# A change to a kernel

A Trainium2 kernel in raw Bass. Each change is traced through the code before it is run; then its result is given, and at the end why.

## The inputs

The reference program's inputs, by name, type and shape:

~~~text
x: float32 [32, 512, 256]
adj: int32 [512, 512]
L0_gnn_W1: float32 [256, 256]
L0_gnn_W2: float32 [256, 256]
L0_gnn_W3: float32 [256, 256]
L1_gnn_W: float32 [256, 256]
L1_gnn_a: float32 [128]
L2_gnn_Wq: float32 [256, 256]
L2_gnn_bq: float32 [256]
L2_gnn_Wk: float32 [256, 256]
L2_gnn_bk: float32 [256]
L2_gnn_Wv: float32 [256, 256]
L2_gnn_bv: float32 [256]
L2_gnn_Wo: float32 [256, 256]
L2_gnn_bo: float32 [256]
L2_gnn_gamma: float32 [256]
L2_gnn_beta: float32 [256]
L3_gnn_W: float32 [4, 256, 64]
L3_gnn_a: float32 [4, 128]
~~~

## The kernel

This version passes the check below. Parts that the changes do not touch are left out, as marked.

~~~python
import concourse.bass as bass
from concourse import mybir
from contextlib import ExitStack
def gnn_stack_kernel(nc, x, adj, W1, W2, W3, gat1_W, gat1_a, Wq, bq, Wk, bk, Wv, bv, Wo, bo,
# ... lines 5 to 14 stand in the diff
    NT = N // P
    KT = C // P
    H = gat3_W.shape[0]
    D = C // H
# ... lines 19 to 25 stand in the diff
    MASKED = -1e30
    LOWEST = -3e38
    QK_SCALE = float(D) ** -0.5
    ctx = ExitStack()
    with ctx:
        def sb(name, shape, dt=f32):
            return ctx.enter_context(nc.sbuf_tensor(name, shape, dt))
        ident = sb("ident", [P, P])
# ... lines 34 to 41 left out
        b_cols = sb("b_cols", [P, 3, KT])
        b_rows = sb("b_rows", [P, 3, C])
        row_any = sb("row_any", [P, NT])
        part_any = sb("part_any", [P, 1])
        all_any = sb("all_any", [1, 1])
        minus_one = sb("minus_one", [P, 1])
# ... lines 48 to 54 stand in the diff
        qT = sets("qT", [P, KT, N])
        qx = sets("qx", [P, NT, QE])
        vals = sets("vals", [P, NT, H * DV])
        pA = sets("pA", [P, NT, N])
        pB = sets("pB", [P, NT, N])
        stats = sets("stats", [P, NT, 6])
        mv = sets("mv", [P, NT, 2])
        rstd = sets("rstd", [P, NT])
        nb = sets("nb", [P, NT])
        rowmax = sets("rowmax", [P, H, NT])
        negmax = sets("negmax", [P, H, NT])
# ... lines 66 to 79 stand in the diff
        elu_b = [[qT[s][:, p, :].rearrange("p (t d) -> p t d", t=NT) for p in range(2)] for s in range(SETS)]
        gat_p = [[pA[s], pB[s]] for s in range(SETS)]
        gat_r = [[qT[s][:, 0, :], qT[s][:, 1, :], hT[s][:, 0, :], hT[s][:, 1, :]] for s in range(SETS)]
        r_dram = {g: [nc.dram_tensor(f"r_dram{g}_{s}", [H * NT, P], f32).ap() for s in range(SETS)] for g in (1, 3)}
        prob2 = [[pA[s], pB[s], pX[0], pX[1]] for s in range(SETS)]
        probT2 = [[pX[2], pA[s], pB[s], pX[2]] for s in range(SETS)]
# ... lines 86 to 91 left out
        ps = ctx.enter_context(nc.psum_tensor("ps", [P, 8, 512], f32))
        def sem(name):
            return ctx.enter_context(nc.semaphore(name))
# ... lines 95 to 101 left out
        setup_ok = sem("setup_ok")
# ... lines 103 to 105 left out
        BANK = {
            "T0": 6, "U": 2, "V0": 6, "E0": 0, "E1": 1, "E2": 4, "E3": 2, "PT0": 1, "PT1": 5, "PT2": 4,
            "PT3": 7, "A": 2, "T1": 0, "Q1.0": 4, "Q1.1": 6, "d1": 2, "bc1": 6, "RT1": 5, "G1.0": 0,
            "G1.1": 4, "G1.2": 1, "G1.3": 5, "T2": 0, "QT": 6, "KT": 0, "V2": 2, "S0.0": 6, "S0.1": 4,
            "S0.2": 6, "S0.3": 4, "S1.0": 0, "S1.1": 6, "S1.2": 0, "S1.3": 2, "PT0.0": 1, "PT0.1": 4,
            "PT0.2": 7, "PT0.3": 3, "PT1.0": 7, "PT1.1": 3, "PT1.2": 2, "PT1.3": 0, "RB0": 3,
            "G2.0": 2, "PT2.0": 4, "PT2.1": 6, "PT2.2": 5, "PT2.3": 1, "PT3.0": 7, "PT3.1": 6,
            "PT3.2": 0, "PT3.3": 5, "RB1": 1, "G2.1": 5, "WO": 2, "T3": 4, "Q3.0": 2, "Q3.1": 6,
            "d3": 6, "bc3": 6, "RT3": 4, "G3.0": 3, "G3.1": 5, "G3.2": 1, "G3.3": 7,
        }
# ... lines 116 to 122 stand in the diff
                t = self.c // SETS
                return t * per + k if self.i is None else self.i * per + (t * per + k)
        class Signal:
            def __init__(self, name, per=1):
                self.per, self.sem = per, sem(name)
            def wait(self, eng, w, k=1):
                if w is not None:
                    eng.wait_ge(self.sem, w.count(self.per, k))
            def wait_apart(self, eng, w, k=1):
                self.wait(eng, w, k)
                eng.sem_inc(waits_done, 1)
        def per_norm(name, per=1, norms=(0, 1, 2, 3, "in")):
            return {n: Signal(f"{name}_{n}", per) for n in norms}
# ... lines 136 to 146 stand in the diff
        hT_ready = per_norm("hT_ready", 1, LAYERS)
        uTp_ready = Signal("uTp_ready")
# ... lines 149 to 162 left out
        agg0_norm = Signal("agg0_norm", NT)
        x1_ready = Signal("x1_ready", 2)
# ... lines 165 to 173 stand in the diff
        gvals_ready = per_gat("gvals_ready", H)
        rT_ready = per_gat("rT_ready")
        rT_out = per_gat("rT_out")
        r_written = per_gat("r_written", 16)
        r_loaded = per_gat("r_loaded", 32)
# ... lines 179 to 196 left out
        v2_ready = Signal("v2_ready")
        s2_ready = [Signal(f"s2_ready{p}", NT) for p in range(2)]
# ... lines 199 to 211 stand in the diff
        inv_ready = Signal("inv_ready", 2)
        agg2_ready = Signal("agg2_ready", 2)
        oT_ready = Signal("oT_ready", 2)
        wop_ready = Signal("wop_ready")
        o_ready = Signal("o_ready")
# ... lines 217 to 232 stand in the diff
            return ap.rearrange("(t p) n -> p t n", p=P)
        CONST_DMAS = [
            (w3[:, :, :], rows(W3)),
            (wgat[:, 0, :, 0:C], rows(gat1_W)),
            *[(wgat[:, 1, k, 0:C].rearrange("p (h d) -> p h d", h=H),
# ... lines 238 to 250 left out
        def rows_in(bank):
            return ps[:, bank:bank + 2, :].rearrange("p b (t c) -> p (b t) c", c=C)
        def slots(eng, first, slot):
            first(Work(0))
            for n in range(1, B + 2):
                slot(*[Work(n - d) if 0 <= n - d < B else None for d in range(SETS + 1)])
# ... lines 257 to 264 stand in the diff
                s, n = w.s, w.count(1, 0)
                if w.i is not None:
                    n = sp.snap(n)
                xg_ready[3].wait(sp, w, 2)
                sp.dma_start(out_dram[n], xc[s][:, :, :]).then_inc(x_stored[s], 16)
            def load_next(w):
                x1_ready.wait(sp, w, 2)
                load(w)
            def spread(w, g):
# ... lines 274 to 276 left out
                rT_out[g].wait(sp, w)
                sp.dma_start(rows_dram, growT[s][:, :]).then_inc(r_written[g].sem, 16)
                r_written[g].wait(sp, w, 16)
# ... lines 280 to 295 stand in the diff
                sp.dma_start(w12[:, k, :, :], rows(src)).then_inc(w12_in, 16)
            sp.dma_start(adj_i[:, :, :], rows(adj)).then_inc(adj_in, 16)
            for dst, src in CONST_DMAS:
# ... lines 299 to 308 stand in the diff
        def _(pool):
            nc.gpsimd.memset(ident[:, :], 0.0).then_inc(ident_ok, 1)
            nc.gpsimd.memset(minus_half[:, :], -0.5).then_inc(ident_ok, 1)
            pool.wait_ge(ident_ok, 2)
            nc.gpsimd.affine_select(out=ident[:, :], in_=ident[:, :], compare_op=ALU.not_equal,
                                    fill=1.0, base=0, pattern=[[-1, P]],
                                    channel_multiplier=1).then_inc(ident_ok, 1)
            def deviation(w, norm):
                if w is None:
                    return
# ... lines 319 to 326 stand in the diff
                if w is None:
                    return
                s = w.s
                values = vals[s][:, :, :].rearrange("p t (h e) -> p t h e", h=H)
                gval_ready[g].wait(pool, w, 2)
                for h in range(H):
                    last = nc.gpsimd.tensor_tensor(
                        values[:, :, h, 0:D], qx[s][:, :, h * D:(h + 1) * D],
                        gval[s][:, 0, :, h:h + 1].broadcast_to([P, NT, D]), ALU.mult)
# ... lines 336 to 341 stand in the diff
                s = w.s
                elu_r[g].wait(pool, w, p + 1)
                nc.gpsimd.tensor_tensor(elu_a[s][p], elu_a[s][p], xc[s][:, :, p * 2 * D:(p + 1) * 2 * D],
                                        ALU.add).then_inc(xr_ready[g].sem, 1)
            def residual0(w, half):
                if w is None:
                    return
                s, t = w.s, slice(2 * half, 2 * half + 2)
# ... lines 350 to 356 stand in the diff
                    return
                s = w.s
                hn_ready[2].wait(pool, w, NT)
                nc.gpsimd.tensor_tensor(
                    xc[s][:, :, :], xc[s][:, :, :],
                    b_rows[:, 2, :].unsqueeze(1).broadcast_to([P, NT, C]), ALU.add).then_inc(xb_ready.sem, 1)
            def residual2(w):
# ... lines 364 to 366 left out
                xb_ready.wait(pool, w)
# ... lines 368 to 391 stand in the diff
        def _(act):
            def normalised(w, norm, t):
# ... lines 394 to 402 stand in the diff
                                     scale=rstd[s][:, t:t + 1]).then_inc(hn_ready[norm].sem, 1)
            def h_transposed(w, layer):
# ... lines 405 to 408 left out
                nc.scalar.copy(hT[w.s][:, :, :], ps[:, bank:bank + 2, :]).then_inc(hT_ready[layer].sem, 1)
            def u_out(w):
# ... lines 411 to 413 left out
                nc.scalar.copy(qT[w.s][:, :, :], ps[:, BANK["U"]:BANK["U"] + 2, :]).then_inc(uT_ready.sem, 1)
            def v_out(w, layer):
# ... lines 416 to 418 left out
                nc.scalar.copy(vals[w.s][:, :, 0:C], rows_in(BANK[f"V{layer}"])).then_inc(
# ... lines 420 to 429 left out
            def weights_out0(w, t):
                if w is None:
                    return
                pT0p_ready.wait(act, w, t + 1)
                nc.scalar.copy(pB[w.s][:, t, :], ps[:, BANK[f"PT{t}"], :]).then_inc(pT0_act.sem, 1)
# ... lines 435 to 443 left out
            def q_out(w, g, half):
# ... lines 445 to 448 left out
                nc.scalar.copy(qx[w.s][:, 2 * half:2 * half + 2, :], ps[:, bank:bank + 2, 0:QE]).then_inc(
                    qx_ready[g].sem, 1)
            def gat_row_exp(w, g):
# ... lines 452 to 454 left out
                gexp_ready[g].wait(act, w, 3)
# ... lines 456 to 465 left out
            def elu_relu(w, g, p):
                if w is None:
                    return
                s = w.s
                z = hn[s][:, :, p * 2 * D:(p + 1) * 2 * D]
                gnorm[g].wait(act, w, 2 * p + 2)
                nc.scalar.activation(elu_a[s][p], z, ACT.Relu).then_inc(elu_r[g].sem, 1)
# ... lines 473 to 479 left out
            def elu_exp(w, g, p):
                if w is None:
                    return
                s = w.s
                elu_m[g].wait(act, w, p + 1)
                nc.scalar.activation(elu_b[s][p], elu_b[s][p], ACT.Exp, scale=-1.0).then_inc(elu_e[g].sem, 1)
# ... lines 486 to 494 left out
            def exp2(w, h, t):
                if w is None:
                    return
                s, row = w.s, prob2[w.s][h][:, t, :]
                if t == 0:
                    shift2.wait(act, w, h // 2 + 1)
                nc.scalar.activation(row, row, ACT.Exp, bias=negmax[s][:, h, t:t + 1], scale=QK_SCALE,
                                     accum_out=rowsum[s][:, h, t:t + 1]).then_inc(p2_ready[h].sem, 1)
            def weights_out2(w, h, t):
                if w is None:
# ... lines 505 to 520 stand in the diff
                rinv2.wait(act, w, p + 1)
                nc.scalar.copy(kT[w.s][:, p, :].rearrange("p (t h d) -> p t h d", t=NT, h=2),
                               rinv[w.s][:, 2 * p:2 * p + 2, :].rearrange("p h t -> p t h").unsqueeze(3)
                               .broadcast_to([P, NT, 2, D])).then_inc(invc_ready.sem, 1)
            def inverse_out(w, p):
# ... lines 526 to 528 left out
                nc.scalar.copy(kT[w.s][:, p, :], ps[:, BANK[f"RB{p}"], :]).then_inc(inv_ready.sem, 1)
            def slot(a, b, c, d):
# ... lines 531 to 539 left out
                exp0(a, 3); weights_out0(a, 2); normalised(b, 2, 3); gat_row_exp(c, 3); gat_exp(c, 3)
                h_transposed(b, 2); relu0(a, 0); relu0(a, 1); relu0(a, 2); relu0(a, 3)
                biased_out(b, "QT", 0); biased_out(b, "QT", 1); biased_out(b, "KT", 0)
                biased_out(b, "KT", 1); normalised(a, 1, 0); normalised(a, 1, 1); normalised(a, 1, 2)
# ... lines 544 to 552 stand in the diff
                nc.scalar.activation(act_probe[:, :], minus_half[:, 0:1], ACT.Exp)
                normalised(a, 0, 0); normalised(a, 0, 1); normalised(a, 0, 2); normalised(a, 0, 3)
                h_transposed(a, 0); u_out(a); exp0(a, 0); exp0(a, 1); weights_out0(a, 0); v_out(a, 0)
                exp0(a, 2); exp0(a, 3); weights_out0(a, 2); relu0(a, 0); relu0(a, 1); relu0(a, 2)
# ... lines 557 to 559 left out
                act.wait_ge(setup_ok, SETUP)
            slots(act, first, slot)
        @block.vector
        def _(dve):
            def statistics(w, norm):
# ... lines 565 to 573 stand in the diff
                    {1: x1_ready, 2: xg_ready[1], 3: x2_ready}[norm].wait(dve, w, 1 if norm == 3 else 2)
                for t in range(NT):
                    last = nc.vector.bn_stats(stats[s][:, t, :], src[:, t, :])
                last.then_inc(stats_ok[norm].sem, 1)
            def mean_and_variance(w, norm):
# ... lines 579 to 581 left out
                stats_ok[norm].wait_apart(dve, w, 1)
                for t in range(NT):
                    last = nc.vector.bn_aggr(mv[s][:, t, :], stats[s][:, t, :])
                last.then_inc(mv_ready[norm].sem, 1)
            def shift_of_norm(w, norm):
# ... lines 587 to 593 stand in the diff
            def masked_max0(w, t):
# ... lines 595 to 602 left out
            def lrelu0(w, t):
                if w is None:
                    return
                row = pA[w.s][:, t, :]
                masked0.wait(dve, w, t + 1)
                nc.vector.scalar_tensor_tensor(out=row, in0=row, scalar=SLOPE, in1=row,
                                               op0=ALU.mult, op1=ALU.max).then_inc(lrelu_ready.sem, 1)
# ... lines 610 to 620 left out
            def weights_out0(w, t):
                if w is None:
                    return
                pT0p_ready.wait(dve, w, t + 1)
                nc.vector.tensor_copy(pB[w.s][:, t, :], ps[:, BANK[f"PT{t}"], :]).then_inc(pT0_dve.sem, 1)
# ... lines 626 to 630 left out
            def gat_max_t(w, g):
                if w is None:
                    return
                s = w.s
# ... lines 635 to 651 stand in the diff
                                        ALU.subtract).then_inc(gexp_ready[g].sem, 1)
                gexp_ready[g].wait(dve, w, 1)
                nc.vector.tensor_scalar(gexp[s][:, 1, :, :], gexp[s][:, 1, :, :], -(1 - SLOPE), 0.0,
                                        ALU.mult, ALU.min).then_inc(gexp_ready[g].sem, 1)
            def gat_rows_out(w, g):
                if w is None:
                    return
                rT_ready[g].wait(dve, w)
                nc.vector.tensor_copy(growT[w.s][:, :], ps[0:H * NT, BANK[f"RT{g}"], 0:P]).then_inc(rT_out[g].sem, 1)
            def gat_weights(w, g, h, *ts):
# ... lines 662 to 680 left out
            def gat_norm(w, g, h):
                if w is None:
                    return
                s = w.s
                agg = ps[:, BANK[f"G{g}.{h}"], 0:NT * DV].rearrange("p (t e) -> p t e", t=NT)
                gagg_ready[g].wait(dve, w, h + 1)
                nc.vector.reciprocal(rinv[s][:, h, :], agg[:, :, D]).then_inc(grinv[g].sem, 1)
                grinv[g].wait(dve, w, h + 1)
                nc.vector.tensor_tensor(
                    hn[s][:, :, h * D:(h + 1) * D], agg[:, :, 0:D],
                    rinv[s][:, h, :].unsqueeze(2).broadcast_to([P, NT, D]), ALU.mult).then_inc(gnorm[g].sem, 1)
            def gat_out(w, g, p):
# ... lines 693 to 697 left out
                nc.vector.scalar_tensor_tensor(
                    out=xc[s][:, :, p * 2 * D:(p + 1) * 2 * D], in0=elu_b[s][p], scalar=minus_one[:, 0:1],
                    in1=elu_a[s][p], op0=ALU.add, op1=ALU.add).then_inc(xg_ready[g].sem, 1)
            def masked_max2(w, p, t, hh):
                if w is None:
                    return
                s, h = w.s, 2 * p + hh
                if hh == 0:
                    s2_ready[p].wait_apart(dve, w, t + 1)
                nc.vector.tensor_tensor_reduce(
                    out=prob2[s][h][:, t, :], in0=ps[:, BANK[f"S{p}.{t}"] + hh, :], in1=mask_nz[:, t, :],
                    scale=1.0, scalar=LOWEST, op0=ALU.add, op1=ALU.max,
                    accum_out=rowmax[s][:, h, t:t + 1]).then_inc(masked2[p].sem, 1)
            def softmax_shift2(w, p):
# ... lines 712 to 714 left out
                masked2[p].wait(dve, w, 2 * NT)
                nc.vector.tensor_scalar(negmax[s][:, hs, :], rowmax[s][:, hs, :],
                                        -QK_SCALE, None, ALU.mult).then_inc(shift2.sem, 1)
            def weights_out2(w, h, t):
                if w is None:
# ... lines 720 to 742 stand in the diff
                s = w.s
                p2_ready[2 * p].wait(dve, w, NT)
                p2_ready[2 * p + 1].wait(dve, w, NT)
                hs = slice(2 * p, 2 * p + 2)
                nc.vector.reciprocal(rinv[s][:, hs, :], rowsum[s][:, hs, :]).then_inc(rinv2.sem, 1)
# ... lines 748 to 754 left out
            def o_out(w):
# ... lines 756 to 758 left out
                nc.vector.tensor_tensor(hn[w.s][:, :, :], rows_in(BANK["WO"]),
                                        b_rows[:, 0, :].unsqueeze(1).broadcast_to([P, NT, C]),
                                        ALU.add).then_inc(o_ready.sem, 1)
# ... lines 762 to 768 left out
            def slot(a, b, c, d):
                statistics(a, 0); inverse_sums2(c, 1); weights_out2(c, 2, 3); weights_out2(c, 3, 0)
                weights_out2(c, 3, 2); mean_and_variance(a, 0); gat_weights(b, 1, 0, 0, 1, 2, 3)
                norm2(c, 0); gat_weights(b, 1, 1, 0); shift_of_norm(a, 0); norm2(c, 1)
                gat_weights(b, 1, 1, 1, 2, 3); gat_weights(b, 1, 2, 0, 1, 2); o_out(c); statistics(c, "in")
                mean_and_variance(c, "in"); gat_weights(b, 1, 2, 3); gat_norm(b, 1, 0)
                gat_weights(b, 1, 3, 0); shift_of_norm(c, "in"); gat_weights(b, 1, 3, 1, 2, 3)
                gat_norm(b, 1, 1); times_gamma(c); gat_norm(b, 1, 2); statistics(c, 3); masked_max0(a, 0)
# ... lines 777 to 783 stand in the diff
                masked_max2(b, 1, 0, 1); gat_weights(c, 3, 0, 1, 2); masked_max2(b, 0, 1, 0)
                masked_max2(b, 0, 1, 1); masked_max2(b, 0, 2, 0); masked_max2(b, 0, 2, 1)
# ... lines 786 to 797 stand in the diff
                nc.vector.tensor_copy(w12T[:, :, :, :].rearrange("p a k c -> p (a k) c"),
                                      ps[:, 0:4, 0:C]).then_inc(setup_ok, 1)
# ... lines 800 to 804 left out
            def product_out():
                dve.wait_ge(setup_pe, 2)
                nc.vector.tensor_copy(wA[:, :, :], ps[:, 4:6, 0:C]).then_inc(setup_ok, 1)
                dve.wait_ge(masks_ok, 2)
            def gat_vectors(g, side):
                dve.wait_ge(bias_in, BIASES)
                dve.wait_ge(consts_in, CONSTS)
                for k in range(KT):
# ... lines 813 to 820 left out
                    nc.vector.reduce_sum(wgat[:, g, k, C + side * H:C + (side + 1) * H],
                                         wa_tmp[:, side, k, :, :], AX.X).then_inc(wa_ok, 1)
            def neighbours():
# ... lines 824 to 826 left out
                nc.vector.reduce_max(row_any[:, :], mask_nz[:, :, :], AX.X).then_inc(poison_ok, 1)
                dve.wait_ge(poison_ok, 1)
                nc.vector.tensor_reduce(part_any[:, :], row_any[:, :], AX.X, ALU.min).then_inc(poison_ok, 1)
            def adjacency_out():
                dve.wait_ge(setup_pe, 3)
                nc.vector.tensor_copy(adjT[:, :, :], ps[:, 0:4, :]).then_inc(setup_ok, 1)
            def bias_out():
                dve.wait_ge(setup_pe, 4)
                nc.vector.tensor_tensor(b_rows[:, 0, :], ps[:, 4, 0:C], b_rows[:, 0, :],
                                        ALU.add).then_inc(setup_ok, 1)
            def least_neighbours():
                dve.wait_ge(setup_pe, 5)
                nc.vector.tensor_reduce(all_any[:, :], ps[0:1, 5, 0:P], AX.X, ALU.min).then_inc(setup_ok, 1)
            def second_vectors(w):
                if w is None or w.c != 1:
                    return
                gat_vectors(1, 0)
                gat_vectors(1, 1)
            def poison():
# ... lines 846 to 849 left out
                nc.vector.tensor_scalar(minus_one[:, :], minus_one[:, :], -1.0, None,
                                        ALU.add).then_inc(setup_ok, 1)
            def first(a):
                statistics(a, 0); mean_and_variance(a, 0); shift_of_norm(a, 0); factors_out(); masks()
                product_out(); masked_max0(a, 0); masked_max0(a, 1); masked_max0(a, 2); lrelu0(a, 0)
                masked_max0(a, 3); softmax_shift0(a); lrelu0(a, 1); lrelu0(a, 2); lrelu0(a, 3)
# ... lines 856 to 862 stand in the diff
        def _(pe):
            def transposed(w, layer, t):
                if w is None:
                    return
                s, bank = w.s, BANK[f"T{layer}"]
                hn_ready[layer].wait(pe, w, t + 1)
                for k in range(KT):
                    last = nc.tensor.transpose(ps[:, bank + k, t * P:(t + 1) * P],
                                               hn[s][:, t, k * P:(k + 1) * P], ident[:, :])
                if t == NT - 1:
                    last.then_inc(hTp_ready[layer].sem, 1)
# ... lines 874 to 914 left out
            def weights_transposed0(w, t):
                if w is None:
                    return
                p0_ready.wait(pe, w, t + 1)
                for j in range(NT):
                    last = nc.tensor.transpose(ps[:, BANK[f"PT{t}"], j * P:(j + 1) * P],
                                               pA[w.s][:, t, j * P:(j + 1) * P], ident[:, :])
                last.then_inc(pT0p_ready.sem, 1)
            def aggregate0(w, t):
                if w is None:
                    return
                s = w.s
                if t == 0:
                    v0_ready.wait(pe, w)
                (pT0_act if t % 2 == 0 else pT0_dve).wait(pe, w, t // 2 + 1)
                for j in range(NT):
                    last = nc.tensor.matmul(rows_in(BANK["A"])[:, t, :], pB[s][:, t, j * P:(j + 1) * P],
                                            vals[s][:, j, 0:C], start=(j == 0), stop=(j == NT - 1))
                if t == NT - 1:
                    last.then_inc(agg0_ready.sem, 1)
            def q_rows(w, g, t):
# ... lines 936 to 938 left out
                    hT_ready[g].wait(pe, w)
# ... lines 940 to 956 stand in the diff
                grow_ready[g].wait(pe, w)
                nc.tensor.transpose(ps[0:H * NT, BANK[f"RT{g}"], 0:P], grow[w.s][:, :, :].rearrange("p h t -> p (h t)"),
                                    ident[:, :]).then_inc(rT_ready[g].sem, 1)
# ... lines 960 to 966 left out
            def gat_aggregate(w, g, h):
# ... lines 968 to 1003 left out
            def weights_transposed2(w, h, t):
                if w is None:
                    return
                p2_ready[h].wait(pe, w, t + 1)
                for j in range(NT):
                    last = nc.tensor.transpose(ps[:, BANK[f"PT{h}.{t}"], j * P:(j + 1) * P],
                                               prob2[w.s][h][:, t, j * P:(j + 1) * P], ident[:, :])
                last.then_inc(pT2p_ready[h].sem, 1)
# ... lines 1012 to 1019 left out
            def aggregate2(w, p):
# ... lines 1021 to 1025 left out
                for h in (2 * p, 2 * p + 1):
                    pT2_act[h].wait(pe, w, 2)
                    pT2_dve[h].wait(pe, w, 2)
# ... lines 1029 to 1045 left out
            def slot(a, b, c, d):
# ... lines 1047 to 1049 left out
                gnorm[3].wait(pe, d, 4); weights_transposed2(c, 3, 0); weights_transposed2(c, 2, 2)
                weights_transposed2(c, 2, 3); weights_transposed2(c, 3, 1); weights_transposed2(c, 3, 2)
                pT2_act[2].wait(pe, c, 2); weights_transposed2(c, 3, 3); inverse_spread(c, 0)
                pT2_dve[2].wait(pe, c, 2); inverse_spread(c, 1); aggregate2(c, 1); gat_aggregate(b, 1, 0)
# ... lines 1054 to 1068 left out
                weights_transposed0(a, 0)
                if a is None:
# ... lines 1071 to 1078 stand in the diff
                agg0_norm.wait(pe, a, 4); v_rows(b, 2, 0); scores2(b, 0, 0); scores2(b, 1, 0)
                rT_out[3].wait(pe, c); scores2(b, 0, 1)
                masked2[0].wait(pe, b, 2); scores2(b, 0, 2); v_rows(b, 2, 1)
                masked2[1].wait(pe, b, 2); transposed(a, 1, 0); v_rows(b, 2, 2); transposed(a, 1, 1)
                v_rows(b, 2, 3); transposed(a, 1, 2)
                masked2[0].wait(pe, b, 4); scores2(b, 0, 3)
                masked2[0].wait(pe, b, 6); scores2(b, 1, 1); transposed(a, 1, 3)
# ... lines 1086 to 1088 left out
                gat_aggregate(c, 3, 0)
                masked2[0].wait(pe, b, 8); q_rows(a, 1, 0); scores2(b, 1, 2)
                gnorm[3].wait(pe, c, 1); scores2(b, 1, 3); q_rows(a, 1, 1)
                masked2[1].wait(pe, b, 4); q_rows(a, 1, 2)
                masked2[1].wait(pe, b, 6); weights_transposed2(b, 0, 0); q_rows(a, 1, 3)
# ... lines 1094 to 1104 stand in the diff
                pT2_act[0].wait(pe, b, 2)
                if a is None and b is None:
                    idle_turns(BANK["G3.3"], 9)
                gat_aggregate(c, 3, 3)
# ... lines 1109 to 1117 left out
            def product():
                pe.wait_ge(setup_ok, 1)
# ... lines 1120 to 1124 left out
                pe.wait_ge(setup_ok, 2)
# ... lines 1126 to 1138 left out
            def poison():
                pe.wait_ge(poison_ok, 2)
                nc.tensor.transpose(ps[0:1, 5, 0:P], part_any[:, 0:1], ident[:, :]).then_inc(setup_pe, 1)
                pe.wait_ge(setup_ok, 4)
                nc.tensor.transpose(ps[:, 5, 0:1], all_any[0:1, 0:1].broadcast_to([1, P]),
                                    ident[0:1, 0:1]).then_inc(setup_pe, 1)
            def first(a):
# ... lines 1146 to 1149 left out
                weights_transposed0(a, 0); weights_transposed0(a, 1); v0_ready.wait(pe, a); aggregate0(a, 0)
                weights_transposed0(a, 2); weights_transposed0(a, 3); aggregate0(a, 1); aggregate0(a, 2)
                pT0_dve.wait(pe, a, 2); aggregate0(a, 3); agg0_norm.wait(pe, a, 4); masked0.wait(pe, a, 1)
                pT0_act.wait(pe, a, 1); pT0_dve.wait(pe, a, 1); pT0_act.wait(pe, a, 2); adjacency()
                bias_row(); poison(); agg0_norm.wait(pe, a, 4); idle_turns(6, 23); pe.wait_ge(setup_ok, 6)
# ... lines 1155 to 1162 stand in the diff
        "L2_gnn_bq", "L2_gnn_Wk", "L2_gnn_bk", "L2_gnn_Wv", "L2_gnn_bv", "L2_gnn_Wo", "L2_gnn_bo",
        "L2_gnn_gamma", "L2_gnn_beta", "L3_gnn_W", "L3_gnn_a"]
# ... lines 1165 to 1179 left out
~~~

## The check

Each version is built for the chip and then run in the instruction-level simulator with its race detector on. The run must end, and the outputs must be finite and agree with the reference within bounds. A version can fail by a data race, a semaphore race, a deadlock, NaN or inf, wrong values, a read of memory that it has not written, or a refusal by the build. The simulator fills memory that was never written with NaN and refuses most reads of bytes that still belong to an earlier tile.

## Change 1, to the kernel above

~~~diff
--- before.py
+++ after.py
@@ -5,10 +5,10 @@
                      gamma, beta, gat3_W, gat3_a, out):
     f32 = mybir.dt.float32
     i32 = mybir.dt.int32
-    u16 = mybir.dt.uint16
     ALU = mybir.AluOpType
     ACT = mybir.ActivationFunctionType
     AX = mybir.AxisListType
+    REDUCE = bass.bass_isa.ReduceOp
     P = 128
     HALF = P // 2
     B, N, C = x.shape
@@ -19,7 +19,6 @@
     QE = C + 2 * H
     DV = D + 1
     SETS = 3
-    X_SETS = 2
     ROUNDS = (B - 2) // SETS
     EPS = 1e-5
     SLOPE = 0.2
@@ -48,7 +47,7 @@
         act_probe = sb("act_probe", [P, 1])
         def sets(name, shape):
             return [sb(f"{name}{s}", shape) for s in range(SETS)]
-        x_in = [sb(f"x_in{s}", [P, NT, C]) for s in range(X_SETS)]
+        x_in = sets("x_in", [P, NT, C])
         xc = sets("xc", [P, NT, C])
         hn = sets("hn", [P, NT, C])
         hT = sets("hT", [P, KT, N])
@@ -66,14 +65,12 @@
         rowsum = sets("rowsum", [P, H, NT])
         rinv = sets("rinv", [P, H, NT])
         dm = sets("dm", [P, H])
-        dmax = sets("dmax", [H, 1])
+        dtop = sets("dtop", [P, H])
         gexp = sets("gexp", [P, 2, NT, H])
         gval = sets("gval", [P, 2, NT, H])
         grow = sets("grow", [P, H, NT])
         growT = sets("growT", [H * NT, P])
         pX = [sb(f"pX{n}", [P, NT, N]) for n in range(3)]
-        SPLIT = ((1, 0), (1, 1))
-        halves = {ht: sb(f"halves{ht[0]}_{ht[1]}", [P, 2, N], u16) for ht in SPLIT}
         kT = [qx[s][:, :, :].rearrange("p t c -> p (t c)")[:, 0:KT * N].rearrange("p (k n) -> p k n", k=KT)
               for s in range(SETS)]
         elu_a = [[qx[s][:, :, p * 2 * D:(p + 1) * 2 * D] for p in range(2)] for s in range(SETS)]
@@ -116,7 +113,7 @@
         SETUP = 6
         class Work:
             def __init__(self, c, i=None):
-                self.c, self.i, self.s, self.x = c, i, c % SETS, c % X_SETS
+                self.c, self.i, self.s = c, i, c % SETS
             def count(self, per, k):
                 return self.c * per + k if self.i is None else self.i * (SETS * per) + (self.c * per + k)
             def turn(self, per, k):
@@ -136,11 +133,12 @@
         def per_gat(name, per=1):
             return {g: Signal(f"{name}_{g}", per) for g in (1, 3)}
         LAYERS = (0, 1, 2, 3)
-        x_loaded = [sem(f"x_loaded{s}") for s in range(X_SETS)]
+        x_loaded = [sem(f"x_loaded{s}") for s in range(SETS)]
         x_stored = [sem(f"x_stored{s}") for s in range(SETS)]
         stats_ok = per_norm("stats_ok")
         mv_ready = per_norm("mv_ready")
-        rstd_ready = per_norm("rstd_ready", 2)
+        var_eps = per_norm("var_eps")
+        rstd_ready = per_norm("rstd_ready")
         nb_ready = per_norm("nb_ready")
         hn_ready = per_norm("hn_ready", NT)
         hTp_ready = per_norm("hTp_ready", 1, LAYERS)
@@ -165,9 +163,7 @@
         qp_ready = per_gat("qp_ready", 2)
         qx_ready = per_gat("qx_ready", 2)
         dm_ready = per_gat("dm_ready")
-        dT_ready = per_gat("dT_ready")
-        dmax_ready = per_gat("dmax_ready")
-        dmax_bc = per_gat("dmax_bc")
+        dtop_ready = per_gat("dtop_ready")
         gexp_ready = per_gat("gexp_ready", 3)
         grow_ready = per_gat("grow_ready")
         gval_ready = per_gat("gval_ready", 2)
@@ -199,13 +195,9 @@
         masked2 = [Signal(f"masked2_{p}", 2 * NT) for p in range(2)]
         shift2 = Signal("shift2", 2)
         p2_ready = [Signal(f"p2_ready{h}", NT) for h in range(H)]
-        pT2p_ready = [Signal(f"pT2p_ready{h}", NT - sum(g == h for g, _ in SPLIT)) for h in range(H)]
-        def turns(h, t):
-            return sum((h, u) not in SPLIT for u in range(t + 1))
+        pT2p_ready = [Signal(f"pT2p_ready{h}", NT) for h in range(H)]
         pT2_act = [Signal(f"pT2_act{h}", NT // 2) for h in range(H)]
         pT2_dve = [Signal(f"pT2_dve{h}", NT // 2) for h in range(H)]
-        halves_ready = {ht: Signal(f"halves_ready{ht[0]}_{ht[1]}") for ht in SPLIT}
-        halvesT_in = {ht: Signal(f"halvesT_in{ht[0]}_{ht[1]}", 16) for ht in SPLIT}
         rinv2 = Signal("rinv2", 2)
         invc_ready = Signal("invc_ready", 2)
         invp_ready = Signal("invp_ready", 2)
@@ -217,16 +209,6 @@
         xb_ready = Signal("xb_ready")
         og_ready = Signal("og_ready")
         x2_ready = Signal("x2_ready")
-        def words(w, h, t):
-            return prob2[w.s][h][:, t, :].bitcast(u16)
-        def split_of(w, h, t):
-            return words(w, h, t).rearrange("p (n q) -> p q n", q=2)
-        def turned(w, h, t):
-            return words(w, h, t).rearrange("p (b n) -> p b n", n=P)
-        def turned_flat(w, h, t):
-            return words(w, h, t).rearrange("p (q n) -> p q n", q=2)
-        def joined(w, h, t):
-            return probT2[w.s][h][:, t, :].bitcast(u16).rearrange("p (n q) -> p q n", q=2)
         x_dram = x.rearrange("b (t p) c -> b p t c", p=P)
         out_dram = out.rearrange("b (t p) c -> b p t c", p=P)
         def rows(ap):
@@ -257,8 +239,11 @@
         block = ctx.enter_context(nc.Block())
         @block.sync
         def _(sp):
-            def load(w, ahead=X_SETS):
-                sp.dma_start(x_in[w.x][:, :, :], x_dram[w.c + ahead]).then_inc(x_loaded[w.x], 16)
+            def load(w, ahead=SETS):
+                s, n = w.s, w.count(1, ahead)
+                if w.i is not None:
+                    n = sp.snap(n)
+                sp.dma_start(x_in[s][:, :, :], x_dram[n]).then_inc(x_loaded[s], 16)
             def store(w):
                 if w is None:
                     return
@@ -280,16 +265,9 @@
                 for dst, first in ((qT[s], 0), (hT[s], 2)):
                     src = rows_dram.rearrange("(o h t) p -> o h (t p)", o=1, h=H)[:, first:first + 2, :]
                     sp.dma_start(dst[:, :, :], src.broadcast_to([P, 2, N])).then_inc(r_loaded[g].sem, 16)
-            def turn_halves(w, h, t):
-                if w is None:
-                    return
-                halves_ready[h, t].wait(sp, w)
-                sp.dma_start_transpose(turned(w, h, t), halves[h, t][:, :, :].rearrange("p q n -> p (q n)")).then_inc(
-                    halvesT_in[h, t].sem, 16)
             def slot(a, b, c, more=True):
                 if more:
                     load_next(a)
-                turn_halves(b, 1, 0); turn_halves(b, 1, 1)
                 spread(a, 1); store(c); spread(b, 3)
             load(Work(0), 0)
             for k, src in enumerate((W1, W2)):
@@ -299,10 +277,10 @@
                 sp.dma_start(dst, src).then_inc(consts_in, 16)
             for s in range(SETS):
                 sp.sem_inc(x_stored[s], 16)
-                if 0 < s < X_SETS:
+                if s > 0:
                     load(Work(s), 0)
             for n in range(B + 2):
-                slot(*[Work(n - d) if 0 <= n - d < B else None for d in range(SETS)], more=n + X_SETS < B)
+                slot(*[Work(n - d) if 0 <= n - d < B else None for d in range(SETS)], more=n + SETS < B)
             for s in range(SETS):
                 sp.wait_ge(x_stored[s], 16 * (1 + len(range(s, B, SETS))))
         @block.gpsimd
@@ -319,8 +297,8 @@
                 s = w.s
                 mv_ready[norm].wait_apart(pool, w, 1)
                 nc.gpsimd.tensor_scalar(rstd[s][:, :], mv[s][:, :, 1], EPS, None,
-                                        ALU.add).then_inc(rstd_ready[norm].sem, 1)
-                rstd_ready[norm].wait(pool, w, 1)
+                                        ALU.add).then_inc(var_eps[norm].sem, 1)
+                var_eps[norm].wait(pool, w)
                 nc.gpsimd.tensor_tensor(rstd[s][:, :], rstd[s][:, :], minus_half[:, :],
                                         ALU.pow).then_inc(rstd_ready[norm].sem, 1)
             def gat_values(w, g):
@@ -336,6 +314,12 @@
                     if h == 0:
                         last = nc.gpsimd.tensor_copy(values[:, :, :, D], gval[s][:, 0, :, :])
                     last.then_inc(gvals_ready[g].sem, 1)
+            def gat_top(w, g):
+                if w is None:
+                    return
+                dm_ready[g].wait(pool, w)
+                nc.gpsimd.partition_all_reduce(dtop[w.s][:, :], dm[w.s][:, :], P, REDUCE.max).then_inc(
+                    dtop_ready[g].sem, 1)
             def gat_residual(w, g, p):
                 if w is None:
                     return
@@ -350,7 +334,7 @@
                 if half == 0:
                     pool.wait_ge(x_stored[s], w.turn(16, 16))
                 agg0_norm.wait(pool, w, 2 * half + 2)
-                nc.gpsimd.tensor_tensor(xc[s][:, t, :], x_in[w.x][:, t, :], hn[s][:, t, :],
+                nc.gpsimd.tensor_tensor(xc[s][:, t, :], x_in[s][:, t, :], hn[s][:, t, :],
                                         ALU.add).then_inc(x1_ready.sem, 1)
             def plus_beta(w):
                 if w is None:
@@ -368,24 +352,17 @@
                 og_ready.wait(pool, w)
                 nc.gpsimd.tensor_tensor(xc[s][:, :, :], xc[s][:, :, :], hn[s][:, :, :],
                                         ALU.add).then_inc(x2_ready.sem, 1)
-            def split_halves(w, h, t):
-                if w is None:
-                    return
-                p2_ready[h].wait(pool, w, t + 1)
-                if w.c:
-                    halvesT_in[h, t].wait(pool, Work(w.c - 1), 16)
-                nc.gpsimd.tensor_copy(halves[h, t][:, :, :], split_of(w, h, t)).then_inc(halves_ready[h, t].sem, 1)
             def slot(a, b, c, d):
                 gat_values(b, 1); deviation(a, 0); deviation(c, "in"); residual2(c); gat_residual(b, 1, 0)
-                deviation(c, 3); gat_residual(b, 1, 1); deviation(b, 2); plus_beta(b); residual0(a, 0)
-                residual0(a, 1); gat_values(c, 3); deviation(a, 1)
-                split_halves(b, 1, 1); gat_residual(c, 3, 0); gat_residual(c, 3, 1)
+                deviation(c, 3); gat_residual(b, 1, 1); deviation(b, 2); plus_beta(b); gat_top(c, 3)
+                residual0(a, 0); residual0(a, 1); gat_values(c, 3); deviation(a, 1); gat_top(a, 1); gat_residual(c, 3, 0)
+                gat_residual(c, 3, 1)
             def load_biases():
                 for dst, src in BIAS_DMAS:
                     pool.dma_start(dst, src, allow_slow_non_contiguous=True).then_inc(bias_in, 16)
             def first(a):
                 pool.wait_ge(ident_ok, 3)
-                deviation(a, 0); load_biases(); residual0(a, 0); residual0(a, 1); deviation(a, 1)
+                deviation(a, 0); load_biases(); residual0(a, 0); residual0(a, 1); deviation(a, 1); gat_top(a, 1)
                 pool.wait_ge(bias_in, BIASES)
             slots(pool, first, slot)
         @block.scalar
@@ -394,9 +371,9 @@
                 if w is None:
                     return
                 s = w.s
-                src = x_in[w.x] if norm == 0 else hn[s] if norm == "in" else xc[s]
+                src = {0: x_in, "in": hn}.get(norm, xc)[s]
                 if t == 0:
-                    rstd_ready[norm].wait(act, w, 2)
+                    rstd_ready[norm].wait(act, w)
                     nb_ready[norm].wait(act, w)
                 nc.scalar.activation(hn[s][:, t, :], src[:, t, :], ACT.Identity if norm == "in" else ACT.Relu,
                                      bias=nb[s][:, t:t + 1],
@@ -505,16 +482,8 @@
                     return
                 if h == 3 and t == 1:
                     agg2_ready.wait(act, w, 1)
-                if h == 2 and t == 0:
-                    pT2_dve[1].wait(act, w, 1)
-                pT2p_ready[h].wait(act, w, turns(h, t))
+                pT2p_ready[h].wait(act, w, t + 1)
                 nc.scalar.copy(probT2[w.s][h][:, t, :], ps[:, BANK[f"PT{h}.{t}"], :]).then_inc(pT2_act[h].sem, 1)
-            def join_halves(w, h, t):
-                if w is None:
-                    return
-                halvesT_in[h, t].wait(act, w, 16)
-                pT2p_ready[0].wait(act, w, t + 1)
-                nc.scalar.copy(joined(w, h, t), turned_flat(w, h, t)).then_inc(pT2_act[h].sem, 1)
             def inverse_columns(w, p):
                 if w is None:
                     return
@@ -544,9 +513,9 @@
                 normalised(a, 1, 3); v_out(b, 2); h_transposed(a, 1); exp2(b, 1, 0); exp2(b, 1, 1)
                 exp2(b, 1, 2); exp2(b, 0, 0); exp2(b, 0, 1); q_out(a, 1, 0); weights_out2(b, 0, 0)
                 exp2(b, 1, 3); q_out(a, 1, 1); exp2(b, 0, 2); exp2(b, 0, 3); exp2(b, 2, 0); elu_min(c, 3, 0)
-                exp2(b, 2, 1); weights_out2(b, 0, 2)
+                pT2p_ready[0].wait(act, b, 2); weights_out2(b, 1, 1); exp2(b, 2, 1); weights_out2(b, 0, 2)
                 gat_row_exp(a, 1); exp2(b, 2, 2); exp2(b, 3, 0); weights_out2(b, 2, 0)
-                join_halves(b, 1, 1); weights_out2(b, 1, 3); elu_relu(c, 3, 0); exp2(b, 3, 1); exp2(b, 2, 3); elu_exp(c, 3, 0)
+                weights_out2(b, 1, 3); elu_relu(c, 3, 0); exp2(b, 3, 1); exp2(b, 2, 3); elu_exp(c, 3, 0)
                 exp2(b, 3, 2); elu_relu(c, 3, 1); elu_min(c, 3, 1); elu_exp(c, 3, 1)
             def first(a):
                 act.wait_ge(ident_ok, 2)
@@ -565,9 +534,9 @@
                 if w is None:
                     return
                 s = w.s
-                src = x_in[w.x] if norm == 0 else hn[s] if norm == "in" else xc[s]
+                src = {0: x_in, "in": hn}.get(norm, xc)[s]
                 if norm == 0:
-                    dve.wait_ge(x_loaded[w.x], 16 * (w.c // X_SETS + 1))
+                    dve.wait_ge(x_loaded[s], w.turn(16, 16))
                 elif norm == "in":
                     o_ready.wait(dve, w)
                 else:
@@ -587,7 +556,7 @@
                 if w is None:
                     return
                 s = w.s
-                rstd_ready[norm].wait(dve, w, 2)
+                rstd_ready[norm].wait(dve, w)
                 nc.vector.scalar_tensor_tensor(
                     out=nb[s][:, :], in0=mv[s][:, :, 0], scalar=-1.0, in1=rstd[s][:, :],
                     op0=ALU.mult, op1=ALU.mult).then_inc(nb_ready[norm].sem, 1)
@@ -635,17 +604,12 @@
                 qx_ready[g].wait(dve, w, 2)
                 nc.vector.reduce_max(dm[s][:, :], qx[s][:, :, C + H:QE].rearrange("p t h -> p h t"),
                                      AX.X).then_inc(dm_ready[g].sem, 1)
-            def gat_max(w, g):
-                if w is None:
-                    return
-                dT_ready[g].wait(dve, w)
-                nc.vector.reduce_max(dmax[w.s][:, :], ps[0:H, BANK[f"d{g}"], 0:P], AX.X).then_inc(dmax_ready[g].sem, 1)
             def gat_shift(w, g):
                 if w is None:
                     return
                 s = w.s
-                top = ps[:, BANK[f"bc{g}"], 0:H].unsqueeze(1).broadcast_to([P, NT, H])
-                dmax_bc[g].wait(dve, w)
+                top = dtop[s][:, :].unsqueeze(1).broadcast_to([P, NT, H])
+                dtop_ready[g].wait(dve, w)
                 nc.vector.tensor_tensor(gexp[s][:, 1, :, :], qx[s][:, :, C:C + H], top,
                                         ALU.add).then_inc(gexp_ready[g].sem, 1)
                 nc.vector.tensor_tensor(gexp[s][:, 0, :, :], qx[s][:, :, C + H:QE], top,
@@ -720,23 +684,8 @@
                     return
                 if h == 3 and t == 0:
                     agg2_ready.wait(dve, w, 1)
-                if h == 2 and t == 1:
-                    pT2_act[1].wait(dve, w, 1)
-                pT2p_ready[h].wait(dve, w, turns(h, t))
+                pT2p_ready[h].wait(dve, w, t + 1)
                 nc.vector.tensor_copy(probT2[w.s][h][:, t, :], ps[:, BANK[f"PT{h}.{t}"], :]).then_inc(pT2_dve[h].sem, 1)
-            def split_halves(w, h, t):
-                if w is None:
-                    return
-                p2_ready[h].wait(dve, w, t + 1)
-                if w.c:
-                    halvesT_in[h, t].wait(dve, Work(w.c - 1), 16)
-                nc.vector.tensor_copy(halves[h, t][:, :, :], split_of(w, h, t)).then_inc(halves_ready[h, t].sem, 1)
-            def join_halves(w, h, t):
-                if w is None:
-                    return
-                halvesT_in[h, t].wait(dve, w, 16)
-                pT2p_ready[0].wait(dve, w, t + 1)
-                nc.vector.tensor_copy(joined(w, h, t), turned_flat(w, h, t)).then_inc(pT2_dve[h].sem, 1)
             def inverse_sums2(w, p):
                 if w is None:
                     return
@@ -777,7 +726,7 @@
                 mean_and_variance(c, 3); gat_norm(b, 1, 3); gat_out(b, 1, 0); masked_max0(a, 1)
                 shift_of_norm(c, 3); masked_max0(a, 2); lrelu0(a, 0); masked_max0(a, 3); gat_out(b, 1, 1)
                 softmax_shift0(a); statistics(b, 2); lrelu0(a, 1); mean_and_variance(b, 2); lrelu0(a, 2)
-                shift_of_norm(b, 2); lrelu0(a, 3); second_vectors(a); weights_out0(a, 1); gat_max_t(c, 3); gat_max(c, 3)
+                shift_of_norm(b, 2); lrelu0(a, 3); second_vectors(a); weights_out0(a, 1); gat_max_t(c, 3)
                 inverse_sum0(a); gat_shift(c, 3); weights_out0(a, 3); gat_rows_out(c, 3); statistics(a, 1)
                 mean_and_variance(a, 1); gat_weights(c, 3, 0, 0); masked_max2(b, 0, 0, 0)
                 masked_max2(b, 0, 0, 1); masked_max2(b, 1, 0, 0); shift_of_norm(a, 1)
@@ -786,12 +735,12 @@
                 gat_weights(c, 3, 0, 3); masked_max2(b, 0, 3, 0); gat_weights(c, 3, 1, 0)
                 masked_max2(b, 0, 3, 1); masked_max2(b, 1, 1, 0); masked_max2(b, 1, 1, 1)
                 softmax_shift2(b, 0); gat_weights(c, 3, 1, 1); gat_norm(c, 3, 0); gat_weights(c, 3, 1, 2)
-                masked_max2(b, 1, 2, 0); masked_max2(b, 1, 2, 1); split_halves(b, 1, 0); gat_weights(c, 3, 1, 3)
+                masked_max2(b, 1, 2, 0); masked_max2(b, 1, 2, 1); gat_weights(c, 3, 1, 3)
                 gat_weights(c, 3, 2, 0, 1); masked_max2(b, 1, 3, 0); gat_weights(c, 3, 2, 2)
                 masked_max2(b, 1, 3, 1); gat_max_t(a, 1); softmax_shift2(b, 1); gat_weights(c, 3, 2, 3)
-                gat_norm(c, 3, 1); gat_max(a, 1); inverse_sums2(b, 0)
+                gat_norm(c, 3, 1); weights_out2(b, 1, 0); inverse_sums2(b, 0)
                 weights_out2(b, 0, 1); gat_shift(a, 1); gat_weights(c, 3, 3, 0, 1, 2); gat_rows_out(a, 1)
-                gat_weights(c, 3, 3, 3); weights_out2(b, 0, 3); join_halves(b, 1, 0); weights_out2(b, 2, 1); weights_out2(b, 1, 2)
+                gat_weights(c, 3, 3, 3); weights_out2(b, 0, 3); weights_out2(b, 2, 1); weights_out2(b, 1, 2)
                 gat_norm(c, 3, 2); gat_norm(c, 3, 3); gat_out(c, 3, 0); gat_out(c, 3, 1)
             def factors_out():
                 dve.wait_ge(setup_pe, 1)
@@ -856,7 +805,7 @@
                 gat_vectors(0, 0); gat_vectors(0, 1); weights_out0(a, 1); inverse_sum0(a)
                 weights_out0(a, 3); neighbours(); bias_out(); least_neighbours(); statistics(a, 1)
                 mean_and_variance(a, 1); shift_of_norm(a, 1); poison(); adjacency_out(); gat_max_t(a, 1)
-                gat_max(a, 1); gat_shift(a, 1); gat_rows_out(a, 1)
+                gat_shift(a, 1); gat_rows_out(a, 1)
                 dve.wait_ge(setup_ok, SETUP)
             slots(dve, first, slot)
         @block.tensor
@@ -940,17 +889,6 @@
                 last = to_row(w, hT, wgat[:, g // 2, :, :], BANK[f"Q{g}.{t // 2}"], t, QE, 1)
                 if t % 2:
                     last.then_inc(qp_ready[g].sem, 1)
-            def gat_max_across(w, g):
-                if w is None:
-                    return
-                dm_ready[g].wait(pe, w)
-                nc.tensor.transpose(ps[0:H, BANK[f"d{g}"], 0:P], dm[w.s][:, :], ident[:, :]).then_inc(dT_ready[g].sem, 1)
-            def gat_max_spread(w, g):
-                if w is None:
-                    return
-                dmax_ready[g].wait_apart(pe, w, 1)
-                nc.tensor.transpose(ps[:, BANK[f"bc{g}"], 0:H], dmax[w.s][:, 0:1].broadcast_to([H, P]),
-                                    ident[0:H, 0:H]).then_inc(dmax_bc[g].sem, 1)
             def gat_rows(w, g):
                 if w is None:
                     return
@@ -1071,8 +1009,8 @@
                     idle_turns(BANK["Q3.0"], 4)
                 q_rows(c, 3, 0); weights_transposed0(a, 1); q_rows(c, 3, 1)
                 v0_ready.wait(pe, a); q_rows(c, 3, 2); transposed(b, 2, 0); q_rows(c, 3, 3)
-                qx_ready[3].wait(pe, c, 1); aggregate0(a, 0); gat_max_across(c, 3); transposed(b, 2, 1)
-                weights_transposed0(a, 2); weights_transposed0(a, 3); gat_max_spread(c, 3)
+                qx_ready[3].wait(pe, c, 1); aggregate0(a, 0); qx_ready[3].wait(pe, c, 2); transposed(b, 2, 1)
+                weights_transposed0(a, 2); weights_transposed0(a, 3)
                 transposed(b, 2, 2); aggregate0(a, 1); transposed(b, 2, 3); gat_rows(c, 3); aggregate0(a, 2)
                 pT0_dve.wait(pe, a, 2); qk_columns(b, "QT", 0); aggregate0(a, 3); qk_columns(b, "KT", 0)
                 qk_columns(b, "QT", 1); qk_columns(b, "KT", 1)
@@ -1094,11 +1032,12 @@
                 qx_ready[1].wait(pe, a, 1)
                 if a is None and b is None:
                     idle_turns(BANK["G3.1"], 8)
-                gat_aggregate(c, 3, 1); gat_max_across(a, 1)
-                masked2[1].wait(pe, b, 8); weights_transposed2(b, 0, 1)
-                gat_max_spread(a, 1); weights_transposed2(b, 1, 2)
-                weights_transposed2(b, 0, 2); weights_transposed2(b, 1, 3)
-                weights_transposed2(b, 0, 3)
+                gat_aggregate(c, 3, 1); qx_ready[1].wait(pe, a, 2)
+                weights_transposed2(b, 1, 0)
+                masked2[1].wait(pe, b, 8); weights_transposed2(b, 1, 1); weights_transposed2(b, 0, 1)
+                weights_transposed2(b, 1, 2)
+                pT2_dve[1].wait(pe, b, 1); weights_transposed2(b, 0, 2); weights_transposed2(b, 1, 3)
+                pT2_act[1].wait(pe, b, 1); weights_transposed2(b, 0, 3)
                 pT2_dve[0].wait(pe, b, 1); weights_transposed2(b, 2, 0)
                 gexp_ready[1].wait(pe, a, 2); weights_transposed2(b, 2, 1); gat_rows(a, 1)
                 gat_aggregate(c, 3, 2)
@@ -1155,8 +1094,8 @@
                 transposed(a, 1, 0)
                 transposed(a, 1, 1); transposed(a, 1, 2); transposed(a, 1, 3); pe.wait_ge(setup_ok, 5)
                 idle_turns(6, 4); q_rows(a, 1, 0); q_rows(a, 1, 1); q_rows(a, 1, 2); q_rows(a, 1, 3)
-                qx_ready[1].wait(pe, a, 1); pe.wait_ge(setup_ok, 6); gat_max_across(a, 1)
-                gat_max_spread(a, 1); gexp_ready[1].wait(pe, a, 2); pe.wait_ge(setup_ok, 5); gat_rows(a, 1)
+                qx_ready[1].wait(pe, a, 1); pe.wait_ge(setup_ok, 6); qx_ready[1].wait(pe, a, 2)
+                gexp_ready[1].wait(pe, a, 2); pe.wait_ge(setup_ok, 5); gat_rows(a, 1)
                 pe.wait_ge(setup_ok, SETUP)
             slots(pe, first, slot)
 _INS = ["x", "adj", "L0_gnn_W1", "L0_gnn_W2", "L0_gnn_W3", "L1_gnn_W", "L1_gnn_a", "L2_gnn_Wq",
~~~

### Trace

1. Hunks in order.
- Names: `u16` goes, `REDUCE` comes, `X_SETS` goes. `x_in` becomes three sets. `dmax` becomes `dtop` [P,H]. The `halves` tiles go.
- `Work.x` goes. `x_loaded` has three entries. `var_eps` is added and `rstd_ready` drops to per 1. `dT_ready`, `dmax_ready` and `dmax_bc` are replaced by `dtop_ready`.
- `pT2p_ready` is NT for every head. The halves semaphores and helpers go.
- SP: `load` uses `s` and `c+3`, and the transposing DMAs go.
- Pool: `deviation` semaphores change, `gat_top` is added, `split_halves` goes, and `residual0` reads `x_in[s]`.
- ACT and DVE: sources and waits change. Split and join are replaced by `weights_out2(b,1,1)` and `weights_out2(b,1,0)`.
- PE: `gat_max_across` and `gat_max_spread` go (banks 2 and 6). `weights_transposed2(b,1,0)` and `(b,1,1)` come back on banks 7 and 3.

2. Space. The bank map has `G1.0..3`, so H=4. Taking NT=4, N=512 and C=256 (KT=2), a third `x_in` costs 4·256·4 = 4096 bytes per partition. The two `halves` tiles free 2·(2·512·2) = 4096. `dtop` adds 3·16 and `dmax` frees 3·4, so growth is about 36 bytes. Semaphores: +5 `var_eps`, +2 `dtop_ready`, +1 `x_loaded`, −6 and −4 give a net −2. The change adds almost nothing to either.

3. Input loading. Initially `load(Work(0),0)`, then s=1 and s=2, fill items 0, 1, 2. Slot 0 waits `x1_ready` for item 0 at 2 and loads item 3 into `x_in[0]`. A middle slot n=4 loads item 7 into set 1. The last is n=B−4, loading B−1. DVE waits `w.turn(16,16)`: item 0 needs 16, item 3 needs 32, item 7 needs 48 on set 1, matching one 16 per load. Could two loads share a semaphore in flight? Item 3's load follows `residual0` of item 0, which descends from DVE's wait on item 0's load, so no. The overwritten bytes were read by statistics, `normalised` and `residual0`, all ahead of `x1_ready`=2.

4. Norm semaphores. `deviation` increments `var_eps` once, waits for c+1, then increments `rstd_ready` once. ACT and DVE now wait k=1 with per=1. The first value means the pow has finished, since the +EPS instruction no longer touches that semaphore. The Pool dependency through `rstd` keeps its wait. Closed.

5. `gat_top`. `dm[s]` [P,H] is written by `gat_max_t`, which increments `dm_ready`. Pool waits for it, reduces with max across 128 partitions, and writes `dtop[s]`. Both operands are SBUF, which GpSimd can reach, and cross-partition reduction is work the Trainium skill's GPSIMD page assigns to that engine. The former path gave the maximum per head, spread over all partitions, so the values match. `gat_shift` reads `dtop[s]` after `dtop_ready`, with shape [P,NT,H] as before. The call's argument order and any library requirement are not settled by a printed line; a small doubt remains.

6. Is `dm` or `dtop` overwritten too early? The next `gat_max_t` on that set comes after DVE waited `dtop_ready`, hence after Pool read `dm`. The next `gat_top` on that set waits for `dm_ready` of the other layer. Between them Pool also ran `gat_values`, whose `gval_ready` follows the exponentials of `gexp`, which both `gat_shift` reads produced. Closed by that chain.

7. Deadlock through Pool order. `gat_top(c,3)` stands after `plus_beta(b)`, which waits for `hn_ready[2]`=NT. ACT reaches `normalised(b,2,3)` after `weights_out0(a,2)`, which needs PE's `weights_transposed0(a,2)`. PE now gets there after `qx_ready[3]`=2, with no dependency on the maximum. DVE's `gat_shift(c,3)` then proceeds, then `gat_exp(c,3)`, then `relu0(a)`, and `residual0(a)` comes after `gat_top(c,3)` on Pool. No cycle. `gat_top(a,1)` precedes `gat_residual(c,3,0)`. It needs only DVE `gat_max_t(a,1)`, which stands before `gat_out(c,3,0)`. No cycle.
In `first`, Pool reaches `gat_top(a,1)` after `deviation(a,1)`. DVE ran `gat_max_t(a,1)` before its `gat_shift(a,1)`, and `load_biases` was already issued.

8. PE waits removed with the maximum. After `q_rows(c,3,·)` on banks 4 to 7, the waits `qx_ready[3]` 1 and 2 come before PT2 (bank 4) and PT3 (bank 7) are written. `gat_rows(c,3)` writes bank 4, last read by ACT `weights_out0(a,2)`. It waits for `grow_ready[3]`, and ACT runs `gat_row_exp(c,3)` later than that copy. `gat_rows(a,1)` writes bank 5, where G3.1 was read by `gat_norm(c,3,1)`; `gexp_ready[1]`=2 comes from `gat_shift(a,1)`, later on DVE. PT2.1 on bank 6 follows `qx_ready[1]`=2.

9. Restored transposes and banks. `(b,1,0)` writes bank 7. Previous users are Q1.1 (closed by `qx_ready[1].wait(pe, a, 2)`) and S0.2 and S1.1 (masked waits 6 and 4 earlier). `(b,1,1)` writes bank 3, used by S1.3 and closed by `masked2[1]` 8. G3.0 there was closed by `gnorm[3]` 1. `(b,1,2)` writes bank 2 and `(b,1,3)` bank 0, both after masked 8. `(b,0,2)` reuses bank 7 after `pT2_dve[1].wait(pe, b, 1)`, and `(b,0,3)` reuses bank 3 after `pT2_act[1].wait(pe, b, 1)`. `(b,2,0)` reuses bank 4 after `pT2_dve[0]` 1. G3.3 reuses bank 7 after `pT2_act[0]` 2.

10. Aliases. `probT2[1]` is `pA`, which is also `prob2[0]`.
- Row 0: DVE waits `pT2p_ready[1]`≥1. PE issued `(b,0,0)` before `(b,1,0)`, and matmuls complete in order per the Trainium skill's TensorE page.
- Row 1: PE issues `(b,1,1)` before `(b,0,1)`, so the head 1 wait alone would be too weak. ACT first waits `pT2p_ready[0].wait(act, b, 2)`. Closed.
- Row 2: DVE has already passed `weights_out2(b,0,3)`, which needs head 0 at 4.
- Row 3: ACT passed `weights_out2(b,2,0)`, whose transpose follows `(b,0,3)`.
- `probT2[2]` is `pB` = `prob2[1]`: rows 0 and 1 of head 2 are written after PE has passed all four head 1 transposes.

11. Counts and progress. `pT2p_ready[1]` gets 4 per item in order 0,1,2,3, with waits t+1. DVE supplies t=0,2 and ACT t=1,3, two each, meeting `pT2_act` and `pT2_dve` at 2. PE at `pT2_dve[1]` 1 needs DVE past `gat_norm(c,3,1)`, whose aggregate PE issued before `(b,1,0)`. PE at `pT2_act[1]` 1 needs ACT past `exp2(b,2,0)`, freed by `softmax_shift2(b,1)`. That stands before `weights_out2(b,1,0)` on DVE, so it is already issued. ACT's head 0 wait at 2 is met by `(b,0,1)`, ahead of the PE wait. No cycle. Drain slots skip by `None`.

12. Weighing. The riskiest access is ACT's write of `pA` row 1 against PE's later `(b,0,1)`, closed by `pT2p_ready[0].wait(act, b, 2)`. Bank 7 reuse is closed by `pT2_dve[1]` 1. The remaining doubts are whether the builder accepts `partition_all_reduce` and whether omitted lines still name something removed. The forecast is a pass.

Verdict before the run: it passes the check (chance of passing: 86 in 100).

### Result

The version passed the check. It also gave the right result on a Trainium2 chip.

## Why change 1 passed

A near version failed with a data race:

~~~text
PsumBankConflict: PSUM bank conflict (core 0): Activation READ(ps) and the earlier PE WRITE(ps) both use PSUM bank 7, partitions 0-31, and nothing orders them: the earlier instruction is PE instruction #407 and engine Activation is only synchronized with PE instructions through #403.
Prior Instruction I-16481 :  PE Matmult out=[dt.float32@ps_set+3968:[[4096, 128], [1, 128]]] in=[dt.float32@ident_set:[[128, 128], [1, 128]], dt.float32@pB0_set+384:[[2048, 128], [1, 128]]] start_tensor_calc=True stop_tensor_calc=True is_transpose=True tile_size=(128, 128) tile_position=(0, 0)  update:S[pT2p_ready1]++1
[cut]
~~~

From that version to this one:

~~~diff
--- before.py
+++ after.py
@@ -1010,5 +1010,5 @@
                 q_rows(c, 3, 0); weights_transposed0(a, 1); q_rows(c, 3, 1)
                 v0_ready.wait(pe, a); q_rows(c, 3, 2); transposed(b, 2, 0); q_rows(c, 3, 3)
-                qx_ready[3].wait(pe, c, 1); aggregate0(a, 0); transposed(b, 2, 1)
+                qx_ready[3].wait(pe, c, 1); aggregate0(a, 0); qx_ready[3].wait(pe, c, 2); transposed(b, 2, 1)
                 weights_transposed0(a, 2); weights_transposed0(a, 3)
                 transposed(b, 2, 2); aggregate0(a, 1); transposed(b, 2, 3); gat_rows(c, 3); aggregate0(a, 2)
@@ -1033,5 +1033,5 @@
                 if a is None and b is None:
                     idle_turns(BANK["G3.1"], 8)
-                gat_aggregate(c, 3, 1)
+                gat_aggregate(c, 3, 1); qx_ready[1].wait(pe, a, 2)
                 weights_transposed2(b, 1, 0)
                 masked2[1].wait(pe, b, 8); weights_transposed2(b, 1, 1); weights_transposed2(b, 0, 1)
@@ -1095,5 +1095,5 @@
                 transposed(a, 1, 1); transposed(a, 1, 2); transposed(a, 1, 3); pe.wait_ge(setup_ok, 5)
                 idle_turns(6, 4); q_rows(a, 1, 0); q_rows(a, 1, 1); q_rows(a, 1, 2); q_rows(a, 1, 3)
-                qx_ready[1].wait(pe, a, 1); pe.wait_ge(setup_ok, 6)
+                qx_ready[1].wait(pe, a, 1); pe.wait_ge(setup_ok, 6); qx_ready[1].wait(pe, a, 2)
                 gexp_ready[1].wait(pe, a, 2); pe.wait_ge(setup_ok, 5); gat_rows(a, 1)
                 pe.wait_ge(setup_ok, SETUP)
~~~

The place where this change could most easily break is PSUM bank 7. `"Q1.1": 6` is read by `q_out(a, 1, 1)` over `bank:bank+2`, so banks 6 and 7. The restored `weights_transposed2(b, 1, 0)` writes `"PT1.0": 7`. Formerly PE waited in `gat_max_across(a, 1)` for `dm_ready`, which DVE raised only after `qx_ready[g].wait(dve, w, 2)`. Moving the maximum to Pool removed that ordering as well. `qx_ready[1].wait(pe, a, 2)` now supplies it directly.

The near version lacks that wait. Its message names a PE transpose at offset 3968 = 7·512 + 384, reading `pB0_set+384` and updating `pT2p_ready1`. That is the last block, j=3, of head 1, row 0. Activation is synchronized only through #403, so the four transposes of that call, ending at #407, are unordered with its read. The reader is likely `q_out(a, 1, 1)`; the message does not print it.

The deciding rule is that two engines on one bank and quadrant need an order, reads included. The message enforces it for partitions 0-31, and the Trainium skill's PSUM page states it, with `PSUM_COLLISION` on the chip. The near version on a chip: not run.

The trace in hindsight. The forecast was right. Step 9 decided it: it names Q1.1 as a user of bank 7 and closes it with `qx_ready[1].wait(pe, a, 2)`.

Step 8 is false in "After `q_rows(c,3,·)` on banks 4 to 7": `"Q3.0": 2` and `"Q3.1": 6` give banks 2, 3, 6 and 7.

Step 6 rested partly on left-out lines for how `gval_ready` follows the exponentials. Step 8 did so for how `grow_ready` follows `gat_row_exp`.

The pass settles the two open doubts: the builder accepts `partition_all_reduce` as called, and no omitted line breaks on a removed name. No second fault was named.

To carry over. When a cross-engine stage is moved off an engine, list what its removed waits implied for PSUM banks that engine writes next, and check that each earlier reader of those banks, including the second bank of a two-bank read, is still waited for.
